# A change to a kernel

A Trainium2 kernel in raw Bass. Each change is traced through the code before it is run; then its result is given, and at the end why.

## The inputs

From the reference program:

~~~python
kernel_name = 'mk_adaln_attn_ffn_d1_seqx_r8_9c1aa7'
~~~

The reference program's inputs, by name, type and shape:

~~~text
x: float32 [128, 32, 512]
itok_B_0_15: int32 [128]
itok_B_0_23: int32 [128]
L0_cond_weights: float32 [16, 32, 32]
L0_attn_w_qa: float32 [512, 192]
L0_attn_g_qa: float32 [192]
L0_attn_w_qb: float32 [192, 6144]
L0_attn_w_kva: float32 [512, 128]
L0_attn_g_kva: float32 [64]
L0_attn_w_kvb: float32 [64, 8192]
L0_attn_w_o: float32 [4096, 512]
L0_cond2_W: float32 [512, 512]
L0_cond2_b: float32 [512]
L0_cond2_lora_As: float32 [32, 512, 16]
L0_cond2_lora_Bs: float32 [32, 16, 512]
L0_ffn_qweight: int32 [64, 512]
L0_ffn_scales: float16 [4, 512]
L0_ffn_qzeros: int32 [4, 64]
L0_ffn_g_idx: int32 [512]
L0_ffn_bias: float16 [512]
~~~

## The kernel

This version passes the check below. Parts that the changes do not touch are left out, as marked.

~~~python
from contextlib import ExitStack
import concourse.bass as bass
from concourse import mybir
F32 = mybir.dt.float32
F32R = mybir.dt.float32r
F16 = mybir.dt.float16
I32 = mybir.dt.int32
ALU = mybir.AluOpType
ACT = mybir.ActivationFunctionType
AX = mybir.AxisListType
P = 128
B, S, D = 128, 32, 512
NTOK = B * S
NT = NTOK // P
BT = P // S
KB = D // P
NH, QR, KVR, RD, ND, VD = 32, 192, 64, 64, 128, 128
QK = RD + ND
HR = RD // 2
QA = QR + KVR + RD
QR1 = QR - P
EPS = 1e-6
CT = 256
NC = NTOK // CT
HH = NH // 2
R = 16
NSLOT = 32
GROUPS = 4
def with_bcast(ap, n):
    return ap.unsqueeze(2).to_broadcast([ap.shape[0], ap.shape[1], n])
def wait_for(eng, sem, count):
    if not (isinstance(count, int) and count <= 0):
        eng.wait_ge(sem, count)
def prepare(nc, t, w, scratch):
    FJ = [(0, P), (P, QR1), (QR, P)]
    NS = NT // 2
    STEPS = 4
    QC, KC = 4 * QK, 4 * (ND + VD)
    FOLD = NH * RD
    with ExitStack() as ctx:
        sb = lambda name, shape, dt=F32: ctx.enter_context(nc.sbuf_tensor(name, shape, dt))
        ps = lambda name, shape: ctx.enter_context(nc.psum_tensor(name, shape, F32))
        sem = lambda name: ctx.enter_context(nc.semaphore(name))
        ident = sb("ident_p", [P, P])
# ... lines 45 to 73 left out
        z_ps = ps("z_ps", [P, 2, 4, P])
        fold_ps = ps("fold_ps", [P, 2, 4, RD])
        out_ps = ps("out_ps", [P, D])
        const_in = sem("p_const_in")
# ... lines 78 to 113 left out
        block = ctx.enter_context(nc.Block())
# ... lines 115 to 124 left out
        def heads_of(n, j):
            return 2 * n + (j - 1) // 2, (j - 1) // 2 % 2, 2 * ((j - 1) % 2)
# ... lines 127 to 140 left out
            def load_x(n, j):
                i = STEPS * n + j
                wait_for(sp, mixed, 2 * (i - 1))
                sp.dma_start(x_in[j % 2][:, :, :], x_rows[bass.ds(i * 2 * P, 2 * P), :].rearrange("(n p) d -> p n d", p=P))\
                    .then_inc(x_loaded[j % 2], 16)
            def store(i):
                cols = bass.ds(i * 2 * P, 2 * P)
                sp.wait_ge(zt_copied, i + 1)
                pair = lambda a: a.rearrange("p t n -> p (t n)")
                sp.dma_start(scratch["kc"][cols, :].rearrange("(t p) r -> p t r", p=P), z[:, :, QR:QR + KVR])\
                    .then_inc(z_stored, 16)
                sp.dma_start(scratch["q_t0"][:, cols], pair(zt[:, 0, :, :])).then_inc(z_stored, 16)
                sp.dma_start(scratch["q_t1"][:, cols], pair(zt[0:QR1, 1, :, :])).then_inc(z_stored, 16)
                sp.dma_start(scratch["k_t"][:, cols], pair(zt[:, 2, :, :])).then_inc(z_stored, 16)
            def step(n, j):
                load_x(n, j)
                if j % 2 == 0:
                    group(2 * n + j // 2, j // 2)
                if not isinstance(n, int) or j >= 2:
                    store(STEPS * n + j - 2)
                if j % 2 == 0:
                    output_rows(2 * n + j // 2, j // 2)
# ... lines 163 to 186 left out
        def _(pool):
            for i in range(2):
                nc.gpsimd.memset(mix[i][:, :, :], 0.0).then_inc(mix_zero, 1)
            pool.wait_ge(mix_zero, 2)
            pool.wait_ge(const_in, 80)
            def step(n, j):
                i = STEPS * n + j
                wait_for(pool, mixed, 2 * (i - 1))
                for tl in range(2):
                    for b in range(BT):
                        c = pool.value_load(cond[0:1, bass.ds(i * 2 * BT + tl * BT + b, 1)], min_val=0, max_val=15)
                        rows = slice(b * S, (b + 1) * S)
                        ins = nc.gpsimd.tensor_copy(mix[j % 2][rows, tl:tl + 1, rows], cond_w[rows, bass.ds(c, 1), :])
                ins.then_inc(mix_built, 1)
            run(pool, step)
# ... lines 202 to 259 left out
            def step(n, j):
                i = STEPS * n + j
                first = isinstance(n, int) and j == 0
                pe.wait_ge(x_loaded[j % 2], 16 * (2 * n + j // 2 + 1))
                pe.wait_ge(mix_built, i + 1)
                mix_tile(i, j, 0)
                mix_tile(i, j, 1)
                if not isinstance(n, int) or j >= 2:
                    fold(n if j else n - 1, (j - 1) % STEPS)
                if first:
                    pe.wait_ge(wa_hi_done, 1)
                    pe.wait_ge(wa_lo_done, 1)
                    project(i, 0)
                    project(i, 1)
                    pe.wait_ge(tab_in, 32)
                else:
                    turn_tokens(i - 1)
                    turn_head(n, j, 0)
                    project(i, 0)
                    turn_head(n, j, 1)
                    project(i, 1)
# ... lines 281 to 391 left out
        def _(dve):
# ... lines 393 to 421 left out
            def fold_lo(g):
                dve.wait_ge(nope_hi, g + 1)
                fv = fold_ps[:, :, :, :].rearrange("p a h r -> p a (h r)")
                cols = bass.ds(FOLD + g * 256, 256)
                lo(w["w0_lo"][:, cols], fv[:, 0, :], w["w0_hi"][:, cols])
                lo(w["w1"][64:128, cols], fv[64:128, 1, :], hi_tmp[64:128, 1, :]).then_inc(nope_done, 1)
            def out_low(m):
                dve.wait_ge(out_hi, m + 1)
                lo(w["n_lo"][:, bass.ds(m, 1), :], out_ps[:, :].unsqueeze(1), w["n_hi"][:, bass.ds(m, 1), :])\
                    .then_inc(out_lo, 1)
# ... lines 432 to 457 left out
            def step(n, j):
                i = STEPS * n + j
                at = lambda k: not isinstance(n, int) or j >= k
                split_y(i, 0)
                split_y(i, 1)
                if j % 2 == 0 and at(2):
                    scale_group(2 * n + j // 2, j // 2, n)
                if at(2):
                    out_low(i - 2)
                if at(3) and j % 2 == 1:
                    fold_lo(2 * n + (j - 3) // 2)
                key_parts(i, 0)
                key_parts(i, 1)
                invert_and_rotate(i)
                if j % 2 == 0 and at(2):
                    rope_lo(2 * n + j // 2, j // 2)
                if not at(1):
                    scale_group(0, 0, 0)
                    rope_lo(0, 0)
            run(dve, step)
            out_low(NS - 2)
            out_low(NS - 1)
            fold_lo(NH // 4 - 1)
def attend(nc, t, w, scratch):
    CTL, CB = CT // P, CT // S
    HW = HH * S
    with ExitStack() as ctx:
        sb = lambda name, shape, dt=F32: ctx.enter_context(nc.sbuf_tensor(name, shape, dt))
        ps = lambda name, shape: ctx.enter_context(nc.psum_tensor(name, shape, F32))
        sem = lambda name: ctx.enter_context(nc.semaphore(name))
# ... lines 488 to 537 left out
        block = ctx.enter_context(nc.Block())
        x_rows = t["x"].rearrange("b s n -> (b s) n")
        @block.sync
        def _(sp):
            sp.dma_start(tab[:, :, :, :], t["rope_features"]).then_inc(tab_in, 16)
            def x_slice(rows, c):
                return rows[bass.ds(c * CT, CT), :].rearrange("(n p) d -> p n d", p=P)
            def load_queries(c, first):
                cols = bass.ds(c * CT, CT)
                if not first:
                    sp.wait_ge(q_lo_done, 2 * c)
                    sp.wait_ge(q_hi_done, 2 * c)
                sp.dma_start(q_in[:, 0, :], scratch["q_t0"][:, cols]).then_inc(q_loaded, 16)
                sp.dma_start(q_in[0:64, 1, :], scratch["q_t1"][:, cols]).then_inc(q_loaded, 16)
                sp.dma_start(q_in[64:128, 1, :], scratch["q_t1"][:, cols]).then_inc(q_loaded, 16)
                if not first:
                    sp.wait_ge(scored, 2 * c)
                sp.dma_start(keys[:, 0, :], scratch["k_t"][:, cols]).then_inc(keys_loaded, 16)
                sp.dma_start(keys[64:128, 1, :], scratch["k_t"][0:64, cols]).then_inc(keys_loaded, 16)
                sp.dma_start(keys[0:64, 1, :], scratch["k_t"][64:128, cols]).then_inc(keys_loaded, 16)
            def load_latents(c, first):
                cols = bass.ds(c * CT, CT)
                if first:
                    sp.wait_ge(kc_zero, 1)
                else:
                    sp.wait_ge(c_bank, 8 * c)
                for b in range(BT):
                    src = scratch["kc"][cols, :].rearrange("(n p) r -> p n r", p=P)[b * S:(b + 1) * S, :, :]
                    sp.dma_start(kc_pad[b * S:(b + 1) * S, :, b, :], src).then_inc(kc_loaded, 16)
            def place(c, hf, first):
                u = 2 * c + hf
                sp.wait_ge(rope_added, 4 * u + 4)
                if not first:
                    sp.wait_ge(scored, u)
                for h in range(4):
                    for x in range(2):
                        row = (64 if h % 2 == 0 else 0) + HR * x
                        sp.dma_start(heads[row:row + HR, h:HH:4, :], rot[HR * h:HR * h + HR, x, :, :])\
                            .then_inc(rope_placed, 16)
            def store(c):
                sp.wait_ge(x_added, c + 1)
                sp.dma_start(x_slice(scratch["x1"], c), x_out[:, :, :]).then_inc(x_stored, 16)
            def load_x(c):
                sp.dma_start(x_in[:, :, :], x_slice(x_rows, c)).then_inc(x_loaded, 16)
            load_queries(0, True)
            place(0, 0, True)
            load_latents(0, True)
            place(0, 1, False)
# ... lines 586 to 594 left out
                place(c, 0, False)
                load_latents(c, False)
                place(c, 1, False)
            store(NC - 2)
            load_x(NC - 1)
            store(NC - 1)
            sp.wait_ge(x_stored, 16 * NC)
# ... lines 602 to 694 left out
        def _(act):
            def split_q(c, first):
                act.wait_ge(q_loaded, 48 * (c + 1))
                if not first:
                    act.wait_ge(q_bank, 16 * c)
                for j in range(2):
                    nc.scalar.activation(q_split[:, 2 * j, :], q_in[:, j, :], ACT.Copy).then_inc(q_hi_done, 1)
            def nope(c, hf, first):
                u = 2 * c + hf
                if not first:
                    act.wait_ge(scored, u)
                for g in range(4):
                    act.wait_ge(q_bank, 8 * u + 2 * g + 2)
                    bank = banks[(2 * g + 1) % 4]
                    nc.scalar.activation(heads[0:64, 4 * g:4 * g + 3:2, :], bank[0:64, :, :], ACT.Copy)
                    nc.scalar.activation(heads[64:128, 4 * g + 1:4 * g + 4:2, :], bank[64:128, :, :], ACT.Copy)\
                        .then_inc(nope_copied, 1)
            def weighed_hi(c, hf):
                u = 2 * c + hf
                for k in range(4):
                    act.wait_ge(c_bank, 4 * u + k + 1)
                    dst = c_hi[:, :, 64 * k:64 * k + 64].rearrange("p j (b s) -> p b j s", b=2)
                    nc.scalar.activation(dst, weighed(k), ACT.Copy).then_inc(c_hi_done, 1)
            def exps(c, hf):
                act.wait_ge(shifted, 2 * c + hf + 1)
                nc.scalar.activation(soft[:, :], soft[:, :], ACT.Exp).then_inc(exped, 1)
            split_q(0, True)
            nope(0, 0, True)
            exps(0, 0)
            nope(0, 1, False)
            weighed_hi(0, 0)
            exps(0, 1)
            with act.Fori(1, NC) as c:
                split_q(c, False)
                nope(c, 0, False)
                weighed_hi(c - 1, 1)
                exps(c, 0)
                nope(c, 1, False)
                weighed_hi(c, 0)
                exps(c, 1)
            weighed_hi(NC - 1, 1)
        @block.gpsimd
        def _(pool):
            nc.gpsimd.memset(kc_pad[:, :, :, :], 0.0).then_inc(kc_zero, 1)
            def add(c, hf, first):
                u = 2 * c + hf
                for g in range(4):
                    pool.wait_ge(rope_scaled, 4 * u + g + 1)
                    if g == 0 and not first:
                        pool.wait_ge(rope_placed, 128 * u)
                    nc.gpsimd.tensor_tensor(rot[:, :, g, :], rot_a[g % 2][:, :, :], rot_b[g % 2][:, :, :],
                                            ALU.add).then_inc(rope_added, 1)
            add(0, 0, True)
            add(0, 1, False)
            with pool.Fori(1, NC) as c:
                add(c, 0, False)
                add(c, 1, False)
        @block.vector
        def _(dve):
# ... lines 754 to 792 left out
            def weighed_lo(c, hf):
                u = 2 * c + hf
                for k in range(4):
                    dve.wait_ge(c_hi_done, 4 * u + k + 1)
                    view = lambda a: a[:, :, 64 * k:64 * k + 64].rearrange("p j (b s) -> p b j s", b=2)
                    nc.vector.tensor_tensor(view(c_lo), weighed(k), view(c_hi).bitcast(F32),
                                            ALU.subtract).then_inc(c_lo_done, 1)
            def residual(c, first):
                dve.wait_ge(out_done, 4 * c + 4)
                dve.wait_ge(x_loaded, 16 * (c + 1))
                if not first:
                    dve.wait_ge(x_stored, 16 * c)
                nc.vector.tensor_tensor(x_out[:, :, :], o_ps[:, :, :], x_in[:, :, :], ALU.add).then_inc(x_added, 1)
            def chunk(c, first_residual):
                split_q(c)
# ... lines 808 to 829 left out
def ffn_weights(nc, t, f, scratch):
    HP = P // 2
    with ExitStack() as ctx:
        sb = lambda name, shape, dt=F32: ctx.enter_context(nc.sbuf_tensor(name, shape, dt))
        ps = lambda name, shape: ctx.enter_context(nc.psum_tensor(name, shape, F32))
        sem = lambda name: ctx.enter_context(nc.semaphore(name))
        w_raw = sb("w_raw", [P, 4, D])
        w_hi = sb("w_hi", [P, 4, D], F32R)
        w_lo = sb("w_lo", [P, 4, D], F32R)
        b_raw = sb("b_raw", [P, 4])
        b_row = sb("b_row", [P, D])
        bias = sb("bias", [P, D], F16)
        packed = sb("packed", [P, D], I32)
        w_int = sb("w_int", [P, D], I32)
        centred = sb("centred", [P, D])
        w_half = sb("w_half", [P, 4, D], F16)
        wf = sb("wf", [P, 4, D], F32R)
        zeros_packed = sb("zeros_packed", [GROUPS, D // 8], I32)
        zeros_int = sb("zeros_int", [GROUPS, D], I32)
        zeros_f = sb("zeros_f", [GROUPS, D])
        scales_h = sb("scales_h", [GROUPS, D], F16)
        scales_f = sb("scales_f", [GROUPS, D])
        g_idx = sb("g_idx", [GROUPS, D], I32)
        g_f = sb("g_f", [GROUPS, D])
        group_no = sb("group_no", [GROUPS, 1])
        pick = sb("pick", [GROUPS, 4, P])
        lora_b = sb("lora_b", [P, 4, D])
        lora_bp = sb("lora_bp", [P, 4, D])
        bt_hi = sb("bt_hi", [P, 4, 4, P], F32R)
        bt_lo = sb("bt_lo", [P, 4, 4, P], F32R)
        b_out = sb("b_out", [P, 4, D])
        z_ps = [ps(f"z_ps{i}", [P, D]) for i in range(2)]
        sc_ps = [ps(f"sc_ps{i}", [P, D]) for i in range(2)]
        turn_ps = [ps(f"bt_ps{i}", [P, 4, P]) for i in range(2)]
        mul_ps = [ps(f"mul_ps{i}", [P, D]) for i in range(2)]
        loads = sem("f_loads")
        unpack = sem("unpack")
        zs_done = sem("zs_done")
        picked = sem("picked")
        spread = sem("spread")
        dq = sem("dq")
        wf_done = sem("wf_done")
        w_hi_done = sem("w_hi_done")
        w_lo_done = sem("w_lo_done")
# ... lines 874 to 880 left out
        bias_done = sem("bias_done")
        b_stored = sem("b_stored")
        block = ctx.enter_context(nc.Block())
        NLOAD = 15
        @block.sync
        def _(sp):
            wv = t["L0_cond2_W"].rearrange("(kk jh j) i -> jh kk j i", jh=2, j=4)
            bv = t["L0_cond2_b"].rearrange("(kk jh j) -> jh kk j", jh=2, j=4)
            for jh in range(2):
                rows = slice(jh * HP, (jh + 1) * HP)
                sp.dma_start(packed[rows, :], t["L0_ffn_qweight"]).then_inc(loads, 16)
                sp.dma_start(w_raw[rows, :, :], wv[jh]).then_inc(loads, 16)
                sp.dma_start(b_raw[rows, :], bv[jh]).then_inc(loads, 16)
            sp.dma_start(zeros_packed[:, :], t["L0_ffn_qzeros"]).then_inc(loads, 16)
            sp.dma_start(scales_h[:, :], t["L0_ffn_scales"]).then_inc(loads, 16)
            for g in range(GROUPS):
                sp.dma_start(g_idx[g:g + 1, :], t["L0_ffn_g_idx"].rearrange("(a k) -> a k", a=1)).then_inc(loads, 16)
            sp.dma_start(bias[64:65, :], t["L0_ffn_bias"].rearrange("(a n) -> a n", a=1)).then_inc(loads, 16)
            sp.dma_start(group_no[:, :], t["group_numbers"]).then_inc(loads, 16)
            sp.dma_start(lora_b[:, :, :], t["L0_cond2_lora_Bs"].rearrange("(m s) r o -> (s r) m o", m=4))\
                .then_inc(loads, 16)
            for m in range(4):
                sp.wait_ge(mul_copied, 5 + m + 1)
                sp.dma_start(scratch["lora_bf"][m * P:(m + 1) * P, :], b_out[:, m, :]).then_inc(b_stored, 16)
            sp.wait_ge(b_stored, 64)
        @block.vector
        def _(dve):
            dve.wait_ge(loads, 16 * NLOAD)
            zv = zeros_int[:, :].rearrange("g (m j) -> g m j", j=8)
            for j in range(8):
                ins = nc.vector.tensor_scalar(zv[:, :, j], zeros_packed[:, :], 4 * j, 15, ALU.logical_shift_right,
                                              ALU.bitwise_and)
            ins.then_inc(unpack, 1)
            dve.wait_ge(unpack, 1)
            nc.vector.tensor_scalar(zeros_f[:, :], zeros_int[:, :], 1.0, None, ALU.add)
            nc.vector.tensor_copy(scales_f[:, :], scales_h[:, :])
            nc.vector.tensor_copy(g_f[:, :], g_idx[:, :]).then_inc(zs_done, 1)
            dve.wait_ge(zs_done, 1)
            gv = g_f[:, :].rearrange("g (kk jh j) -> g j jh kk", jh=2, j=4)
            for j in range(4):
                ins = nc.vector.tensor_scalar(pick[:, j, :].rearrange("g (jh kk) -> g jh kk", jh=2), gv[:, j, :, :],
                                              group_no[:, 0:1], None, ALU.is_equal)
            ins.then_inc(picked, 1)
            for j in range(4):
                for jh in range(2):
                    rows = slice(jh * HP, (jh + 1) * HP)
                    if j > 0 and jh == 0:
                        dve.wait_ge(dq, 3 * j)
                    ins = nc.vector.tensor_scalar(w_int[rows, :], packed[rows, :], 4 * (4 * jh + j), 15,
                                                  ALU.logical_shift_right, ALU.bitwise_and)
                ins.then_inc(dq, 1)
                dve.wait_ge(spread, j + 1)
                dve.wait_ge(dq, 3 * j + 1)
                nc.vector.tensor_tensor(centred[:, :], w_int[:, :], z_ps[j % 2][:, :], ALU.subtract).then_inc(dq, 1)
                dve.wait_ge(dq, 3 * j + 2)
                nc.vector.tensor_tensor(w_half[:, j, :], centred[:, :], sc_ps[j % 2][:, :], ALU.mult).then_inc(dq, 1)
                dve.wait_ge(dq, 3 * j + 3)
                nc.vector.tensor_copy(wf[:, j, :], w_half[:, j, :]).then_inc(wf_done, 1)
            dve.wait_ge(w_hi_done, 1)
            nc.vector.tensor_tensor(w_lo[:, :, :], w_raw[:, :, :], w_hi[:, :, :].bitcast(F32), ALU.subtract)\
                .then_inc(w_lo_done, 1)
            for m in range(4):
                dve.wait_ge(bt_hi_done, m + 1)
                nc.vector.tensor_tensor(bt_lo[:, m, :, :], turn_ps[m % 2][:, :, :], bt_hi[:, m, :, :].bitcast(F32),
                                        ALU.subtract).then_inc(bt_lo_done, 1)
            for k in range(4):
                dve.wait_ge(c_hi_done, k + 1)
                nc.vector.tensor_tensor(f["c_lo"][:, k, :], mul_ps[k % 2][:, :], f["c_hi"][:, k, :].bitcast(F32),
                                        ALU.subtract).then_inc(mul_copied, 1)
            dve.wait_ge(mul_done, 5)
            nc.vector.tensor_tensor(b_row[64:65, :], mul_ps[0][64:65, :], bias[64:65, :], ALU.add).then_inc(mul_copied, 1)
            dve.wait_ge(mul_copied, 5)
            dve.wait_ge(f["rows_zero"], 6)
            for q in range(4):
                ins = nc.vector.tensor_copy(f["b_rows"][q][64:65, :], b_row[64:65, :])
            ins.then_inc(bias_done, 1)
            for m in range(4):
                dve.wait_ge(mul_done, 6 + m)
                nc.vector.tensor_copy(b_out[:, m, :], mul_ps[(m + 1) % 2][:, :]).then_inc(mul_copied, 1)
        @block.scalar
        def _(act):
            act.wait_ge(loads, 16 * NLOAD)
            nc.scalar.activation(w_hi[:, :, :], w_raw[:, :, :], ACT.Copy).then_inc(w_hi_done, 1)
            for m in range(4):
                nc.scalar.activation(lora_bp[:, m, :].rearrange("s (j jh kk) -> s j jh kk", j=4, jh=2),
                                     lora_b[:, m, :].rearrange("s (kk jh j) -> s j jh kk", jh=2, j=4), ACT.Copy)\
                    .then_inc(b_ordered, 1)
            for m in range(4):
                act.wait_ge(bt_turned, m + 1)
                nc.scalar.activation(bt_hi[:, m, :, :], turn_ps[m % 2][:, :, :], ACT.Copy).then_inc(bt_hi_done, 1)
            for k in range(4):
                act.wait_ge(mul_done, k + 1)
                nc.scalar.activation(f["c_hi"][:, k, :], mul_ps[k % 2][:, :], ACT.Copy).then_inc(c_hi_done, 1)
        @block.gpsimd
        def _(pool):
            for q in range(4):
                nc.gpsimd.memset(f["b_rows"][q][64:128, :], 0.0).then_inc(f["rows_zero"], 1)
            for q in range(2):
                nc.gpsimd.memset(f["h_t"][q][64:128, :], 0.0).then_inc(f["rows_zero"], 1)
            pool.wait_ge(f["rows_zero"], 6)
            for q in range(2):
                nc.gpsimd.memset(f["h_t"][q][64:65, :], 1.0).then_inc(f["rows_zero"], 1)
        @block.tensor
        def _(pe):
            pe.wait_ge(loads, 16 * NLOAD)
            pe.wait_ge(f["ident_in"], 16)
            pe.wait_ge(picked, 1)
            for j in range(4):
                if j >= 2:
                    pe.wait_ge(dq, 3 * (j - 1))
                pe.matmul(z_ps[j % 2][:, :], pick[:, j, :], zeros_f[:, :], start=True, stop=True)
                pe.matmul(sc_ps[j % 2][:, :], pick[:, j, :], scales_f[:, :], start=True, stop=True).then_inc(spread, 1)
            for m in range(4):
                if m >= 2:
                    pe.wait_ge(bt_lo_done, m - 1)
                pe.wait_ge(b_ordered, m + 1)
                for j in range(4):
                    mm = pe.transpose(turn_ps[m % 2][:, j, :], lora_bp[:, m, j * P:(j + 1) * P], f["ident"][:, :])
                mm.then_inc(bt_turned, 1)
            pe.wait_ge(wf_done, 4)
            pe.wait_ge(w_lo_done, 1)
            for k in range(4):
                if k >= 2:
                    pe.wait_ge(mul_copied, k - 1)
                for j in range(4):
                    pe.matmul(mul_ps[k % 2][:, :], w_hi[:, j, k::4], wf[:, j, :], start=(j == 0), stop=False)
                    mm = pe.matmul(mul_ps[k % 2][:, :], w_lo[:, j, k::4], wf[:, j, :], start=False, stop=(j == 3))
                mm.then_inc(mul_done, 1)
            pe.wait_ge(mul_copied, 3)
            for j in range(4):
                mm = pe.matmul(mul_ps[0][64:65, :], b_raw[:, j:j + 1], wf[:, j, :].bitcast(F32), start=(j == 0), stop=(j == 3))
            mm.then_inc(mul_done, 1)
            pe.wait_ge(bt_lo_done, 4)
            for m in range(4):
                pe.wait_ge(mul_copied, m + 4)
                for j in range(4):
                    pe.matmul(mul_ps[(m + 1) % 2][:, :], bt_hi[:, m, j, :], wf[:, j, :], start=(j == 0), stop=False)
                    mm = pe.matmul(mul_ps[(m + 1) % 2][:, :], bt_lo[:, m, j, :], wf[:, j, :], start=False, stop=(j == 3))
                mm.then_inc(mul_done, 1)
def feed_forward(nc, t, f, scratch, out):
    RING = 4
    with ExitStack() as ctx:
        sb = lambda name, shape, dt=F32: ctx.enter_context(nc.sbuf_tensor(name, shape, dt))
        ps = lambda name, shape: ctx.enter_context(nc.psum_tensor(name, shape, F32))
        sem = lambda name: ctx.enter_context(nc.semaphore(name))
        slots = sb("slots", [1, B], I32)
        mask = sb("mask", [64, P])
        x1 = [sb(f"x1_{i}", [P, D]) for i in range(RING)]
        adapters = sb("adapters", [P, NSLOT, KB * R])
        lora_a = [sb(f"lora_a{i}", [P, KB, BT, R]) for i in range(2)]
        y = [sb(f"y_{i}", [P, D]) for i in range(RING)]
        xt = [sb(f"xt{i}", [P, KB, P]) for i in range(2)]
        xt_hi = [sb(f"xt_hi{i}", [P, KB, P], F32R) for i in range(2)]
        xt_lo = [sb(f"xt_lo{i}", [P, KB, P], F32R) for i in range(2)]
        xt_ps = [ps(f"xt_ps{i}", [P, KB, P]) for i in range(2)]
        h_ps = [ps(f"h_ps{i}", [P, P]) for i in range(2)]
        f_ps = [ps(f"f_ps{i}", [P, D]) for i in range(2)]
        const_in = sem("ff_const_in")
        adapters_in = sem("adapters_in")
        x1_in = [sem(f"x1_in{i}") for i in range(RING)]
        b_rows_in = [sem(f"b_rows_in{i}") for i in range(RING)]
        x1_turned = sem("x1_turned")
        xt_copied = sem("xt_copied")
# ... lines 1044 to 1050 left out
        y_out = [sem(f"y_out{i}") for i in range(RING)]
        block = ctx.enter_context(nc.Block())
        out_rows = out.rearrange("b s n -> (b s) n")
        @block.sync
        def _(sp):
            sp.dma_start(slots[:, :], t["itok_B_0_23"].rearrange("(a b) -> a b", a=1)).then_inc(const_in, 16)
            sp.dma_start(mask[:, :], t["adapter_mask"]).then_inc(const_in, 16)
            sp.dma_start(adapters[:, :, :], t["L0_cond2_lora_As"].rearrange("s (p k) r -> p s (k r)", k=KB))\
                .then_inc(adapters_in, 16)
            sp.wait_ge(const_in, 32)
            def gather(n, q):
                for b in range(BT):
                    s = sp.value_load(slots[0:1, bass.ds(n * BT + b, 1)], min_val=0, max_val=NSLOT - 1)
                    sp.dma_start(f["b_rows"][q][b * R:(b + 1) * R, :], scratch["lora_bf"][bass.ds(s * R, R), :])\
                        .then_inc(b_rows_in[q], 16)
            for q in range(RING):
                gather(q, q)
            with sp.Fori(1, NT // RING) as i:
                for q in range(RING):
                    sp.wait_ge(f_done, RING * i + q - RING + 1)
                    gather(RING * i + q, q)
        @block.gpsimd
        def _(pool):
            pool.wait_ge(const_in, 32)
            pool.wait_ge(adapters_in, 16)
            def select(n, q, first):
                p = q % 2
                if not (first and q < 2):
                    pool.wait_ge(h_done, n - 1)
                for b in range(BT):
                    s = pool.value_load(slots[0:1, bass.ds(n * BT + b, 1)], min_val=0, max_val=NSLOT - 1)
                    ins = nc.gpsimd.tensor_copy(lora_a[p][:, :, b, :].unsqueeze(1),
                                                adapters[:, bass.ds(s, 1), :].rearrange("p s (k r) -> p s k r", k=KB))
                ins.then_inc(a_ordered, 1)
            for q in range(RING):
                select(q, q, True)
            with pool.Fori(1, NT // RING) as i:
                for q in range(RING):
                    select(RING * i + q, q, False)
        @block.tensor
        def _(pe):
            pe.wait_ge(const_in, 32)
            def turn(i, q, first):
                n = RING * i + q
                pe.wait_ge(x1_in[q], 16 * (i + 1))
                if not (first and q < 2):
                    pe.wait_ge(xt_copied, n - 1)
                xv = x1[q][:, :].rearrange("p (m k) -> p k m", k=KB)
                for k in range(KB):
                    mm = pe.transpose(xt_ps[q % 2][:, k, :], xv[:, k, :], f["ident"][:, :])
                mm.then_inc(x1_turned, 1)
            def layer(i, q, first):
                n, p = RING * i + q, q % 2
                pe.wait_ge(xt_lo_done, n + 1)
                pe.wait_ge(xt_hi_done, n + 1)
                if not (first and q < 2):
                    pe.wait_ge(y_done, n - 1)
                pe.wait_ge(a_ordered, n + 1)
                for k in range(KB):
                    mm = pe.matmul(h_ps[p][0:64, :], lora_a[p][:, k, :, :], xt[p][:, k, :], start=(k == 0), stop=(k == KB - 1))
                mm.then_inc(h_done, 1)
                for k in range(KB):
                    pe.matmul(f_ps[p][:, :], xt_hi[p][:, k, :], f["c_hi"][:, k, :], start=(k == 0), stop=False)
                    pe.matmul(f_ps[p][:, :], xt_hi[p][:, k, :], f["c_lo"][:, k, :], start=False, stop=False)
                    pe.matmul(f_ps[p][:, :], xt_lo[p][:, k, :], f["c_hi"][:, k, :], start=False, stop=False)
                pe.wait_ge(h_masked, n + 1)
                pe.wait_ge(b_rows_in[q], 64 * (i + 1))
                pe.matmul(f_ps[p][:, :], f["h_t"][p][:, :], f["b_rows"][q][:, :], start=False, stop=True).then_inc(f_done, 1)
            turn(0, 0, True)
            for q in range(1, RING):
                turn(0, q, True)
                layer(0, q - 1, True)
            with pe.Fori(1, NT // RING) as i:
                for q in range(RING):
                    turn(i, q, False)
                    layer(i if q else i - 1, (q - 1) % RING, False)
            layer(NT // RING - 1, RING - 1, False)
        @block.scalar
        def _(act):
            def step(i, q, first):
                n, p = RING * i + q, q % 2
                act.wait_ge(x1_turned, n + 1)
                if not (first and q < 2):
                    act.wait_ge(f_done, n - 1)
                nc.scalar.activation(xt[p][:, :, :], xt_ps[p][:, :, :], ACT.Copy).then_inc(xt_copied, 1)
                act.wait_ge(xt_copied, n + 1)
                nc.scalar.activation(xt_hi[p][:, :, :], xt[p][:, :, :], ACT.Copy).then_inc(xt_hi_done, 1)
            def load(n, q):
                act.dma_start(x1[q][:, :], scratch["x1"][bass.ds(n * P, P), :]).then_inc(x1_in[q], 16)
            def store(n, q):
                act.wait_ge(y_done, n + 1)
                act.dma_start(out_rows[bass.ds(n * P, P), :], y[q][:, :]).then_inc(y_out[q], 16)
            for q in range(RING):
                load(q, q)
            for q in range(RING):
                step(0, q, True)
                if q >= 2:
                    store(q - 2, q - 2)
                    load(q - 2 + RING, q - 2)
            with act.Fori(1, NT // RING - 1) as i:
                for q in range(RING):
                    n = RING * i + q
                    step(i, q, False)
                    store(n - 2, (q - 2) % RING)
                    load(n - 2 + RING, (q - 2) % RING)
            last = NT // RING - 1
            for q in range(RING):
                n = NT - RING + q
                step(last, q, False)
                store(n - 2, (q - 2) % RING)
                if q < 2:
                    load(n - 2 + RING, (q - 2) % RING)
            for n in range(NT - 2, NT):
                store(n, n % RING)
            for q in range(RING):
                act.wait_ge(y_out[q], 16 * (NT // RING))
        @block.vector
        def _(dve):
            def split(n, p, first):
                dve.wait_ge(xt_hi_done, n + 1)
                if not first:
                    dve.wait_ge(f_done, n - 1)
                nc.vector.tensor_tensor(xt_lo[p][:, :, :], xt[p][:, :, :], xt_hi[p][:, :, :].bitcast(F32), ALU.subtract)\
                    .then_inc(xt_lo_done, 1)
            def keep_own(i, q, first):
                n, p = RING * i + q, q % 2
                dve.wait_ge(h_done, n + 1)
                if not (first and q < 2):
                    dve.wait_ge(f_done, n - 1)
                nc.vector.tensor_tensor(f["h_t"][p][0:64, :], h_ps[p][0:64, :], mask[:, :], ALU.mult).then_inc(h_masked, 1)
            def finish(i, q, first):
                n, p = RING * i + q, q % 2
                dve.wait_ge(f_done, n + 1)
                if not first:
                    dve.wait_ge(y_out[q], 16 * i)
                nc.vector.tensor_tensor(y[q][:, :], f_ps[p][:, :], x1[q][:, :], ALU.add).then_inc(y_done, 1)
            dve.wait_ge(const_in, 32)
            split(0, 0, True)
            for q in range(RING):
                keep_own(0, q, True)
                split(q + 1, (q + 1) % 2, q + 1 < 2)
                finish(0, q, True)
            with dve.Fori(1, NT // RING - 1) as i:
                for q in range(RING):
                    keep_own(i, q, False)
                    split(RING * i + q + 1, (q + 1) % 2, False)
                    finish(i, q, False)
            last = NT // RING - 1
            for q in range(RING):
                keep_own(last, q, False)
                if q < RING - 1:
                    split(RING * last + q + 1, (q + 1) % 2, False)
                finish(last, q, False)
def build(nc, t, out):
    dram = lambda name, shape: nc.dram_tensor(name, shape, F32).ap()
    scratch = {
        "q_t0": dram("s_q_t0", [P, NTOK]), "q_t1": dram("s_q_t1", [QR1, NTOK]), "k_t": dram("s_k_t", [P, NTOK]),
        "kc": dram("s_kc", [NTOK, KVR]), "x1": dram("s_x1", [NTOK, D]), "lora_bf": dram("s_lora_bf", [NSLOT * R, D]),
    }
    with ExitStack() as ctx:
        sb = lambda name, shape, dt=F32R: ctx.enter_context(nc.sbuf_tensor(name, shape, dt))
        w = {
            "w0_hi": sb("w0_hi", [P, 4096]), "w0_lo": sb("w0_lo", [P, 4096]), "w1": sb("w1", [P, 4096]),
            "n_hi": sb("n_hi", [P, NH // 2, D]), "n_lo": sb("n_lo", [P, NH // 2, D]),
        }
        prepare(nc, t, w, scratch)
        attend(nc, t, w, scratch)
    with ExitStack() as ctx:
        sb = lambda name, shape, dt=F32: ctx.enter_context(nc.sbuf_tensor(name, shape, dt))
        f = {
            "c_hi": sb("fc_hi", [P, KB, D], F32R), "c_lo": sb("fc_lo", [P, KB, D], F32R),
            "b_rows": [sb(f"b_rows{i}", [P, D]) for i in range(4)],
            "h_t": [sb(f"h_t{i}", [P, P]) for i in range(2)],
            "ident": sb("ident_f", [P, P]),
            "ident_in": ctx.enter_context(nc.semaphore("ident_in")),
            "rows_zero": ctx.enter_context(nc.semaphore("rows_zero")),
        }
        with nc.Block() as block:
            @block.sync
            def _(sp):
                sp.dma_start(f["ident"][:, :], t["identity"]).then_inc(f["ident_in"], 16)
                sp.wait_ge(f["ident_in"], 16)
        ffn_weights(nc, t, f, scratch)
        feed_forward(nc, t, f, scratch, out)
def kernel(**inputs):
# ... lines 1236 to 1244 left out
    arrays["rope_tokens"] = np.ascontiguousarray(np.tile(by_token, (BT, 1, 1)))
    by_feature = np.stack([np.stack([cos.T, sin.T], 1), np.stack([-sin.T, cos.T], 1)], 1)
    arrays["rope_features"] = np.ascontiguousarray(np.tile(by_feature, (4, 1, 1, CT // S)))
# ... lines 1248 to 1250 left out
    t = {name: nc.dram_tensor(f"in_{name}", a.shape, mybir.dt.from_np(a.dtype), kind="ExternalInput").ap()
         for name, a in arrays.items()}
    out = nc.dram_tensor("out_0", (B, S, D), F32, kind="ExternalOutput").ap()
# ... lines 1254 to 1257 left out
~~~

## The check

Each version is built for the chip and then run in the instruction-level simulator with its race detector on. The run must end, and the outputs must be finite and agree with the reference within bounds. A version can fail by a data race, a semaphore race, a deadlock, NaN or inf, wrong values, a read of memory that it has not written, or a refusal by the build. The simulator fills memory that was never written with NaN and refuses most reads of bytes that still belong to an earlier tile.

## Change 1, to the kernel above

~~~diff
--- before.py
+++ after.py
@@ -26,6 +26,8 @@
 R = 16
 NSLOT = 32
 GROUPS = 4
+RING = 4
+F_LOADS = 13
 def with_bcast(ap, n):
     return ap.unsqueeze(2).to_broadcast([ap.shape[0], ap.shape[1], n])
 def wait_for(eng, sem, count):
@@ -478,7 +480,7 @@
             out_low(NS - 2)
             out_low(NS - 1)
             fold_lo(NH // 4 - 1)
-def attend(nc, t, w, scratch):
+def attend(nc, t, w, scratch, f):
     CTL, CB = CT // P, CT // S
     HW = HH * S
     with ExitStack() as ctx:
@@ -579,6 +581,21 @@
                 sp.dma_start(x_slice(scratch["x1"], c), x_out[:, :, :]).then_inc(x_stored, 16)
             def load_x(c):
                 sp.dma_start(x_in[:, :, :], x_slice(x_rows, c)).then_inc(x_loaded, 16)
+            def load_ffn_weights(sp):
+                half = P // 2
+                bv = t["L0_cond2_b"].rearrange("(kk jh j) -> jh kk j", jh=2, j=4)
+                for jh in range(2):
+                    rows = slice(jh * half, (jh + 1) * half)
+                    sp.dma_start(f["packed"][rows, :], t["L0_ffn_qweight"]).then_inc(f["raw_in"], 16)
+                    sp.dma_start(f["b_raw"][rows, :], bv[jh]).then_inc(f["raw_in"], 16)
+                sp.dma_start(f["zeros_packed"][:, :], t["L0_ffn_qzeros"]).then_inc(f["raw_in"], 16)
+                sp.dma_start(f["scales"][:, :], t["L0_ffn_scales"]).then_inc(f["raw_in"], 16)
+                for g in range(GROUPS):
+                    sp.dma_start(f["g_idx"][g:g + 1, :], t["L0_ffn_g_idx"].rearrange("(a k) -> a k", a=1))\
+                        .then_inc(f["raw_in"], 16)
+                sp.dma_start(f["bias"][64:65, :], t["L0_ffn_bias"].rearrange("(a n) -> a n", a=1)).then_inc(f["raw_in"], 16)
+                sp.dma_start(f["group_no"][:, :], t["group_numbers"]).then_inc(f["raw_in"], 16)
+                sp.dma_start(f["ident"][:, :], t["identity"]).then_inc(f["raw_in"], 16)
             load_queries(0, True)
             place(0, 0, True)
             load_latents(0, True)
@@ -595,6 +612,7 @@
                 place(c, 0, False)
                 load_latents(c, False)
                 place(c, 1, False)
+            load_ffn_weights(sp)
             store(NC - 2)
             load_x(NC - 1)
             store(NC - 1)
@@ -836,23 +854,15 @@
         w_raw = sb("w_raw", [P, 4, D])
         w_hi = sb("w_hi", [P, 4, D], F32R)
         w_lo = sb("w_lo", [P, 4, D], F32R)
-        b_raw = sb("b_raw", [P, 4])
         b_row = sb("b_row", [P, D])
-        bias = sb("bias", [P, D], F16)
-        packed = sb("packed", [P, D], I32)
         w_int = sb("w_int", [P, D], I32)
         centred = sb("centred", [P, D])
         w_half = sb("w_half", [P, 4, D], F16)
         wf = sb("wf", [P, 4, D], F32R)
-        zeros_packed = sb("zeros_packed", [GROUPS, D // 8], I32)
         zeros_int = sb("zeros_int", [GROUPS, D], I32)
-        zeros_f = sb("zeros_f", [GROUPS, D])
-        scales_h = sb("scales_h", [GROUPS, D], F16)
-        scales_f = sb("scales_f", [GROUPS, D])
-        g_idx = sb("g_idx", [GROUPS, D], I32)
+        zeros = sb("zeros", [GROUPS, D], F16)
         g_f = sb("g_f", [GROUPS, D])
-        group_no = sb("group_no", [GROUPS, 1])
-        pick = sb("pick", [GROUPS, 4, P])
+        pick = sb("pick", [GROUPS, 4, P], F16)
         lora_b = sb("lora_b", [P, 4, D])
         lora_bp = sb("lora_bp", [P, 4, D])
         bt_hi = sb("bt_hi", [P, 4, 4, P], F32R)
@@ -862,7 +872,8 @@
         sc_ps = [ps(f"sc_ps{i}", [P, D]) for i in range(2)]
         turn_ps = [ps(f"bt_ps{i}", [P, 4, P]) for i in range(2)]
         mul_ps = [ps(f"mul_ps{i}", [P, D]) for i in range(2)]
-        loads = sem("f_loads")
+        w_in = sem("w_in")
+        lora_in = sem("lora_in")
         unpack = sem("unpack")
         zs_done = sem("zs_done")
         picked = sem("picked")
@@ -881,45 +892,41 @@
         bias_done = sem("bias_done")
         b_stored = sem("b_stored")
         block = ctx.enter_context(nc.Block())
-        NLOAD = 15
+        packed, b_raw, bias = f["packed"], f["b_raw"], f["bias"]
+        x1_rows = scratch["x1"]
         @block.sync
         def _(sp):
             wv = t["L0_cond2_W"].rearrange("(kk jh j) i -> jh kk j i", jh=2, j=4)
-            bv = t["L0_cond2_b"].rearrange("(kk jh j) -> jh kk j", jh=2, j=4)
             for jh in range(2):
-                rows = slice(jh * HP, (jh + 1) * HP)
-                sp.dma_start(packed[rows, :], t["L0_ffn_qweight"]).then_inc(loads, 16)
-                sp.dma_start(w_raw[rows, :, :], wv[jh]).then_inc(loads, 16)
-                sp.dma_start(b_raw[rows, :], bv[jh]).then_inc(loads, 16)
-            sp.dma_start(zeros_packed[:, :], t["L0_ffn_qzeros"]).then_inc(loads, 16)
-            sp.dma_start(scales_h[:, :], t["L0_ffn_scales"]).then_inc(loads, 16)
-            for g in range(GROUPS):
-                sp.dma_start(g_idx[g:g + 1, :], t["L0_ffn_g_idx"].rearrange("(a k) -> a k", a=1)).then_inc(loads, 16)
-            sp.dma_start(bias[64:65, :], t["L0_ffn_bias"].rearrange("(a n) -> a n", a=1)).then_inc(loads, 16)
-            sp.dma_start(group_no[:, :], t["group_numbers"]).then_inc(loads, 16)
+                sp.dma_start(w_raw[jh * HP:(jh + 1) * HP, :, :], wv[jh]).then_inc(w_in, 16)
             sp.dma_start(lora_b[:, :, :], t["L0_cond2_lora_Bs"].rearrange("(m s) r o -> (s r) m o", m=4))\
-                .then_inc(loads, 16)
+                .then_inc(lora_in, 16)
+            sp.dma_start(f["slots"][:, :], t["itok_B_0_23"].rearrange("(a b) -> a b", a=1)).then_inc(f["const_in"], 16)
+            sp.dma_start(f["mask"][:, :], t["adapter_mask"]).then_inc(f["const_in"], 16)
+            sp.dma_start(f["adapters"][:, :, :], t["L0_cond2_lora_As"].rearrange("s (p k) r -> p s (k r)", k=KB))\
+                .then_inc(f["const_in"], 16)
+            for q in range(RING):
+                sp.dma_start(f["x1"][q][:, :], x1_rows[q * P:(q + 1) * P, :]).then_inc(f["x1_in"][q], 16)
             for m in range(4):
                 sp.wait_ge(mul_copied, 5 + m + 1)
                 sp.dma_start(scratch["lora_bf"][m * P:(m + 1) * P, :], b_out[:, m, :]).then_inc(b_stored, 16)
             sp.wait_ge(b_stored, 64)
         @block.vector
         def _(dve):
-            dve.wait_ge(loads, 16 * NLOAD)
+            dve.wait_ge(f["raw_in"], 16 * F_LOADS)
             zv = zeros_int[:, :].rearrange("g (m j) -> g m j", j=8)
             for j in range(8):
-                ins = nc.vector.tensor_scalar(zv[:, :, j], zeros_packed[:, :], 4 * j, 15, ALU.logical_shift_right,
+                ins = nc.vector.tensor_scalar(zv[:, :, j], f["zeros_packed"][:, :], 4 * j, 15, ALU.logical_shift_right,
                                               ALU.bitwise_and)
             ins.then_inc(unpack, 1)
             dve.wait_ge(unpack, 1)
-            nc.vector.tensor_scalar(zeros_f[:, :], zeros_int[:, :], 1.0, None, ALU.add)
-            nc.vector.tensor_copy(scales_f[:, :], scales_h[:, :])
-            nc.vector.tensor_copy(g_f[:, :], g_idx[:, :]).then_inc(zs_done, 1)
+            nc.vector.tensor_scalar(zeros[:, :], zeros_int[:, :], 1.0, None, ALU.add)
+            nc.vector.tensor_copy(g_f[:, :], f["g_idx"][:, :]).then_inc(zs_done, 1)
             dve.wait_ge(zs_done, 1)
             gv = g_f[:, :].rearrange("g (kk jh j) -> g j jh kk", jh=2, j=4)
             for j in range(4):
                 ins = nc.vector.tensor_scalar(pick[:, j, :].rearrange("g (jh kk) -> g jh kk", jh=2), gv[:, j, :, :],
-                                              group_no[:, 0:1], None, ALU.is_equal)
+                                              f["group_no"][:, 0:1], None, ALU.is_equal)
             ins.then_inc(picked, 1)
             for j in range(4):
                 for jh in range(2):
@@ -936,9 +943,6 @@
                 nc.vector.tensor_tensor(w_half[:, j, :], centred[:, :], sc_ps[j % 2][:, :], ALU.mult).then_inc(dq, 1)
                 dve.wait_ge(dq, 3 * j + 3)
                 nc.vector.tensor_copy(wf[:, j, :], w_half[:, j, :]).then_inc(wf_done, 1)
-            dve.wait_ge(w_hi_done, 1)
-            nc.vector.tensor_tensor(w_lo[:, :, :], w_raw[:, :, :], w_hi[:, :, :].bitcast(F32), ALU.subtract)\
-                .then_inc(w_lo_done, 1)
             for m in range(4):
                 dve.wait_ge(bt_hi_done, m + 1)
                 nc.vector.tensor_tensor(bt_lo[:, m, :, :], turn_ps[m % 2][:, :, :], bt_hi[:, m, :, :].bitcast(F32),
@@ -959,8 +963,10 @@
                 nc.vector.tensor_copy(b_out[:, m, :], mul_ps[(m + 1) % 2][:, :]).then_inc(mul_copied, 1)
         @block.scalar
         def _(act):
-            act.wait_ge(loads, 16 * NLOAD)
+            act.wait_ge(f["raw_in"], 16 * F_LOADS)
+            act.wait_ge(w_in, 32)
             nc.scalar.activation(w_hi[:, :, :], w_raw[:, :, :], ACT.Copy).then_inc(w_hi_done, 1)
+            act.wait_ge(lora_in, 16)
             for m in range(4):
                 nc.scalar.activation(lora_bp[:, m, :].rearrange("s (j jh kk) -> s j jh kk", j=4, jh=2),
                                      lora_b[:, m, :].rearrange("s (kk jh j) -> s j jh kk", jh=2, j=4), ACT.Copy)\
@@ -980,16 +986,19 @@
             pool.wait_ge(f["rows_zero"], 6)
             for q in range(2):
                 nc.gpsimd.memset(f["h_t"][q][64:65, :], 1.0).then_inc(f["rows_zero"], 1)
+            pool.wait_ge(f["rows_zero"], 8)
+            pool.wait_ge(w_hi_done, 1)
+            nc.gpsimd.tensor_tensor(w_lo[:, :, :], w_raw[:, :, :], w_hi[:, :, :].bitcast(F32), ALU.subtract)\
+                .then_inc(w_lo_done, 1)
         @block.tensor
         def _(pe):
-            pe.wait_ge(loads, 16 * NLOAD)
-            pe.wait_ge(f["ident_in"], 16)
+            pe.wait_ge(f["raw_in"], 16 * F_LOADS)
             pe.wait_ge(picked, 1)
             for j in range(4):
                 if j >= 2:
                     pe.wait_ge(dq, 3 * (j - 1))
-                pe.matmul(z_ps[j % 2][:, :], pick[:, j, :], zeros_f[:, :], start=True, stop=True)
-                pe.matmul(sc_ps[j % 2][:, :], pick[:, j, :], scales_f[:, :], start=True, stop=True).then_inc(spread, 1)
+                pe.matmul(z_ps[j % 2][:, :], pick[:, j, :], zeros[:, :], start=True, stop=True)
+                pe.matmul(sc_ps[j % 2][:, :], pick[:, j, :], f["scales"][:, :], start=True, stop=True).then_inc(spread, 1)
             for m in range(4):
                 if m >= 2:
                     pe.wait_ge(bt_lo_done, m - 1)
@@ -1018,15 +1027,10 @@
                     mm = pe.matmul(mul_ps[(m + 1) % 2][:, :], bt_lo[:, m, j, :], wf[:, j, :], start=False, stop=(j == 3))
                 mm.then_inc(mul_done, 1)
 def feed_forward(nc, t, f, scratch, out):
-    RING = 4
     with ExitStack() as ctx:
         sb = lambda name, shape, dt=F32: ctx.enter_context(nc.sbuf_tensor(name, shape, dt))
         ps = lambda name, shape: ctx.enter_context(nc.psum_tensor(name, shape, F32))
         sem = lambda name: ctx.enter_context(nc.semaphore(name))
-        slots = sb("slots", [1, B], I32)
-        mask = sb("mask", [64, P])
-        x1 = [sb(f"x1_{i}", [P, D]) for i in range(RING)]
-        adapters = sb("adapters", [P, NSLOT, KB * R])
         lora_a = [sb(f"lora_a{i}", [P, KB, BT, R]) for i in range(2)]
         y = [sb(f"y_{i}", [P, D]) for i in range(RING)]
         xt = [sb(f"xt{i}", [P, KB, P]) for i in range(2)]
@@ -1035,9 +1039,6 @@
         xt_ps = [ps(f"xt_ps{i}", [P, KB, P]) for i in range(2)]
         h_ps = [ps(f"h_ps{i}", [P, P]) for i in range(2)]
         f_ps = [ps(f"f_ps{i}", [P, D]) for i in range(2)]
-        const_in = sem("ff_const_in")
-        adapters_in = sem("adapters_in")
-        x1_in = [sem(f"x1_in{i}") for i in range(RING)]
         b_rows_in = [sem(f"b_rows_in{i}") for i in range(RING)]
         x1_turned = sem("x1_turned")
         xt_copied = sem("xt_copied")
@@ -1051,13 +1052,11 @@
         y_out = [sem(f"y_out{i}") for i in range(RING)]
         block = ctx.enter_context(nc.Block())
         out_rows = out.rearrange("b s n -> (b s) n")
+        slots, mask, x1, adapters = f["slots"], f["mask"], f["x1"], f["adapters"]
+        const_in, x1_in = f["const_in"], f["x1_in"]
         @block.sync
         def _(sp):
-            sp.dma_start(slots[:, :], t["itok_B_0_23"].rearrange("(a b) -> a b", a=1)).then_inc(const_in, 16)
-            sp.dma_start(mask[:, :], t["adapter_mask"]).then_inc(const_in, 16)
-            sp.dma_start(adapters[:, :, :], t["L0_cond2_lora_As"].rearrange("s (p k) r -> p s (k r)", k=KB))\
-                .then_inc(adapters_in, 16)
-            sp.wait_ge(const_in, 32)
+            sp.wait_ge(const_in, 48)
             def gather(n, q):
                 for b in range(BT):
                     s = sp.value_load(slots[0:1, bass.ds(n * BT + b, 1)], min_val=0, max_val=NSLOT - 1)
@@ -1071,8 +1070,7 @@
                     gather(RING * i + q, q)
         @block.gpsimd
         def _(pool):
-            pool.wait_ge(const_in, 32)
-            pool.wait_ge(adapters_in, 16)
+            pool.wait_ge(const_in, 48)
             def select(n, q, first):
                 p = q % 2
                 if not (first and q < 2):
@@ -1089,7 +1087,7 @@
                     select(RING * i + q, q, False)
         @block.tensor
         def _(pe):
-            pe.wait_ge(const_in, 32)
+            pe.wait_ge(const_in, 48)
             def turn(i, q, first):
                 n = RING * i + q
                 pe.wait_ge(x1_in[q], 16 * (i + 1))
@@ -1141,8 +1139,6 @@
                 act.wait_ge(y_done, n + 1)
                 act.dma_start(out_rows[bass.ds(n * P, P), :], y[q][:, :]).then_inc(y_out[q], 16)
             for q in range(RING):
-                load(q, q)
-            for q in range(RING):
                 step(0, q, True)
                 if q >= 2:
                     store(q - 2, q - 2)
@@ -1184,7 +1180,7 @@
                 if not first:
                     dve.wait_ge(y_out[q], 16 * i)
                 nc.vector.tensor_tensor(y[q][:, :], f_ps[p][:, :], x1[q][:, :], ALU.add).then_inc(y_done, 1)
-            dve.wait_ge(const_in, 32)
+            dve.wait_ge(const_in, 48)
             split(0, 0, True)
             for q in range(RING):
                 keep_own(0, q, True)
@@ -1207,29 +1203,34 @@
         "q_t0": dram("s_q_t0", [P, NTOK]), "q_t1": dram("s_q_t1", [QR1, NTOK]), "k_t": dram("s_k_t", [P, NTOK]),
         "kc": dram("s_kc", [NTOK, KVR]), "x1": dram("s_x1", [NTOK, D]), "lora_bf": dram("s_lora_bf", [NSLOT * R, D]),
     }
-    with ExitStack() as ctx:
-        sb = lambda name, shape, dt=F32R: ctx.enter_context(nc.sbuf_tensor(name, shape, dt))
-        w = {
-            "w0_hi": sb("w0_hi", [P, 4096]), "w0_lo": sb("w0_lo", [P, 4096]), "w1": sb("w1", [P, 4096]),
-            "n_hi": sb("n_hi", [P, NH // 2, D]), "n_lo": sb("n_lo", [P, NH // 2, D]),
+    with ExitStack() as outer:
+        raw = lambda name, shape, dt=F32: outer.enter_context(nc.sbuf_tensor(name, shape, dt))
+        sem = lambda name: outer.enter_context(nc.semaphore(name))
+        f = {
+            "packed": raw("packed", [P, D], I32), "b_raw": raw("b_raw", [P, 4]),
+            "zeros_packed": raw("zeros_packed", [GROUPS, D // 8], I32), "scales": raw("scales", [GROUPS, D], F16),
+            "g_idx": raw("g_idx", [GROUPS, D], I32), "bias": raw("bias", [P, D], F16),
+            "group_no": raw("group_no", [GROUPS, 1]), "ident": raw("ident_f", [P, P]), "raw_in": sem("raw_in"),
         }
-        prepare(nc, t, w, scratch)
-        attend(nc, t, w, scratch)
-    with ExitStack() as ctx:
-        sb = lambda name, shape, dt=F32: ctx.enter_context(nc.sbuf_tensor(name, shape, dt))
-        f = {
+        with ExitStack() as ctx:
+            sb = lambda name, shape, dt=F32R: ctx.enter_context(nc.sbuf_tensor(name, shape, dt))
+            w = {
+                "w0_hi": sb("w0_hi", [P, 4096]), "w0_lo": sb("w0_lo", [P, 4096]), "w1": sb("w1", [P, 4096]),
+                "n_hi": sb("n_hi", [P, NH // 2, D]), "n_lo": sb("n_lo", [P, NH // 2, D]),
+            }
+            prepare(nc, t, w, scratch)
+            attend(nc, t, w, scratch, f)
+        sb = lambda name, shape, dt=F32: outer.enter_context(nc.sbuf_tensor(name, shape, dt))
+        f.update({
             "c_hi": sb("fc_hi", [P, KB, D], F32R), "c_lo": sb("fc_lo", [P, KB, D], F32R),
-            "b_rows": [sb(f"b_rows{i}", [P, D]) for i in range(4)],
+            "b_rows": [sb(f"b_rows{i}", [P, D]) for i in range(RING)],
             "h_t": [sb(f"h_t{i}", [P, P]) for i in range(2)],
-            "ident": sb("ident_f", [P, P]),
-            "ident_in": ctx.enter_context(nc.semaphore("ident_in")),
-            "rows_zero": ctx.enter_context(nc.semaphore("rows_zero")),
-        }
-        with nc.Block() as block:
-            @block.sync
-            def _(sp):
-                sp.dma_start(f["ident"][:, :], t["identity"]).then_inc(f["ident_in"], 16)
-                sp.wait_ge(f["ident_in"], 16)
+            "slots": sb("slots", [1, B], I32), "mask": sb("mask", [64, P]),
+            "adapters": sb("adapters", [P, NSLOT, KB * R]),
+            "x1": [sb(f"x1_{i}", [P, D]) for i in range(RING)],
+            "const_in": sem("ff_const_in"), "x1_in": [sem(f"x1_in{i}") for i in range(RING)],
+            "rows_zero": sem("rows_zero"),
+        })
         ffn_weights(nc, t, f, scratch)
         feed_forward(nc, t, f, scratch, out)
 def kernel(**inputs):
~~~

### Trace

1. Hunks in order.
- Globals `RING = 4`, `F_LOADS = 13`; `attend` takes `f`.
- New `load_ffn_weights(sp)`: DMAs into `packed`, `b_raw`, `zeros_packed`, `scales`, `g_idx`, `bias`, `group_no`, `ident`, all on `raw_in`; called on SP before `store(NC - 2)`.
- `ffn_weights`: those tensors except `ident` leave; `zeros` and `pick` become F16; `loads` gives way to `w_in`, `lora_in`.
- SP there loads `w_raw`, `lora_b`, `slots`, `mask`, `adapters` (`const_in`) and `x1[0..3]` (`x1_in[q]`).
- DVE waits on `raw_in`, drops the `scales_f` copy and the `w_lo` subtract; ACT waits on `raw_in`, `w_in`, `lora_in`; Pool takes the `w_lo` subtract; PE waits on `raw_in`, and `z_ps`, `sc_ps` get F16 operands.
- `feed_forward`: first loads removed, `const_in` waits go to 48.
- `build`: raw tensors allocated before `w`; the rest of `f` after; the `ident_in` block removed.

2. Does `raw_in` reach `16 * F_LOADS`? DMAs: jh 0 and 1 give two each (4), `zeros_packed` 5, `scales` 6, four `g_idx` rows 10, `bias` 11, `group_no` 12, `ident` 13. Total 208 = 16 × 13. The Trainium skill, DMA: Bandwidth & Descriptors, warns that DMAs sharing one semaphore can meet a partial wait early. Here every waiter asks for 208, the final value, so only all thirteen completions meet it.

3. Does anything touch the raw tensors during `attend`? They sit in `outer`, allocated before `w`, so they share no bytes with `prepare` or `attend` tensors. The 13 destinations are disjoint (halves of `packed` and `b_raw`, single rows of `g_idx`). SP in `attend` never waits on `raw_in`, but the semaphore and the tensors live in `outer` until the end, and DVE, ACT and PE each wait for 208 before the first read.

4. Space during `prepare` and `attend`. Added per partition: `packed` 2048, `b_raw` 16, `zeros_packed` 256, `scales` 1024, `g_idx` 2048, `bias` 1024, `group_no` 4, `ident` 512: 6932 bytes. `w` holds 3 × 16384 + 2 × 32768 = 114688. The allocations of `prepare` and `attend` are left out, so the total cannot be formed. This stays an open risk. The choice to leave `w_raw` (8192) out of the early loads suggests a tight budget.

5. Space during `ffn_weights`. `f`: 6932, `c_hi` and `c_lo` 16384, `b_rows` 8192, `h_t` 1024, `slots` 512, `mask` 512, `adapters` 32 × 64 × 4 = 8192, `x1` 8192: 49940. Local: eight tensors of 8192 (`w_raw`, `w_hi`, `w_lo`, `wf`, `lora_b`, `lora_bp`, `b_out`, `bt_hi`) plus `bt_lo` 8192, and about 16 KiB of smaller ones. The sum is near 140 KiB, far below 208 KiB. PSUM is unchanged at 8 banks.

6. The removed `ident_in` block. Its waits were SP's `ident_in >= 16` and PE's. `ident` is now the thirteenth `raw_in` DMA, and `pe.wait_ge(f["raw_in"], 16 * F_LOADS)` precedes the transposes in `ffn_weights` and, on the same PE stream, those in `feed_forward`. The block also stood between `attend` and `ffn_weights`. The tensors of `ffn_weights` now reuse bytes freed by `attend` directly after that block. That reuse rests on the block boundary and, for SP's stores out of `x_out`, on `sp.wait_ge(x_stored, 16 * NC)` before it. One boundary remains at that point.

7. `x1[q]` loads read `scratch["x1"]` rows 0..511 on SP. The writer is `store(c)` on SP in `attend`, which ends with `sp.wait_ge(x_stored, 16 * NC)` = 256, on the same sequencer before the loads are issued. Ordered by that line.

8. `x1_in` counts. After `ffn_weights` each holds 16; `turn(0, q)` waits 16. ACT then loads 4 and 5 into slots 0, 1 (q = 2, 3); trip i = 1 loads n + 2 = 6, 7, 8, 9 into slots 2, 3, 0, 1; the last trip loads 30, 31 into slots 2, 3. Each slot gets 8 loads, 128, and `turn(7, q)` waits 16 × 8. These DMAs may still be in flight at the end of the `ffn_weights` block; semaphore and tiles are in `outer`. DVE's `finish` reads `x1[q]` behind `f_done`, which follows PE's wait. The counts agree.

9. `const_in`: three DMAs give 48, and SP, Pool, PE and DVE all wait for 48, the final value. `adapters` is covered for Pool, `slots` for SP and Pool, `mask` for DVE. The name `load` is still used later; `adapters_in` has no remaining use in printed lines.

10. F16 operands. `tensor_scalar(zeros, zeros_int, 1.0, None, ALU.add)` writes 1..16, exact in fp16. `pick` holds 0 or 1 from `is_equal`. The matmul has `pick[:, j, :]` [4, 128] F16 stationary and [4, 512] F16 moving, into an fp32 bank of 512 columns. Each output is one selected value plus zeros, so the result equals the old fp32 one; `scales` already had F16 dtype as `scales_h`, so the DMA does not cast. Is `zeros` finished before PE reads it? It carries no increment itself; the next DVE instruction increments `zs_done`, DVE waits for it, and `picked` follows. The Trainium skill, PSUM — Partial Sum Buffer, states that the VectorE queue is strict FIFO, so `pe.wait_ge(picked, 1)` covers it.

11. ACT: `w_in >= 32` is the total of two `w_raw` halves; `lora_in >= 16` precedes the `lora_bp` copies. Both are final values. DVE reads `bias`, `packed`, `g_idx`, `group_no` after 208; PE reads `b_raw` after 208.

12. The Pool subtract. `pool.wait_ge(f["rows_zero"], 8)`: 4 + 2 + 2 memsets give 8, reachable. `w_hi_done >= 1` follows ACT's copy, which followed `w_in >= 32`, so `w_raw` and `w_hi` are both complete. Operands are SBUF only, so the PSUM ban on GpSimd is not touched. PE's `pe.wait_ge(w_lo_done, 1)` still guards `w_lo`. No cycle: Pool depends on ACT's first instruction only. The output dtype is F32R; whether GpSimd may write float32r the Trainium skill does not say. The printed Pool instructions write `mix`, `rot`, `kc_pad`, whose dtypes are left out, and `b_rows`, `h_t`, `lora_a`, which are F32. This is the second open risk of refusal.

13. DVE without the `w_hi_done` wait: its next instructions read `turn_ps` and `bt_hi` behind `bt_hi_done`, and none reads `w_raw` or `w_hi`. `dve.wait_ge(f["rows_zero"], 6)` is untouched: the third group of increments comes only after Pool's own wait for 6, so the first six are fixed.

14. Weighing. No printed line gives a certain fault: all new waits ask for final counts and each moved read has its wait. Possible refusals, in order of meeting: SBUF space in `prepare` or `attend` with 6932 more bytes, then the F32R output on GpSimd. The riskiest new access is SP's early read of `scratch["x1"]`, closed by `sp.wait_ge(x_stored, 16 * NC)`. The version is expected to pass, with a build refusal as the main alternative.

Verdict before the run: it passes the check (chance of passing: 62 in 100).

### Result

The version passed the check.

## Why change 1 passed

A near version failed with a data race:

~~~text
RaceCondition: Serialization hazard (Pool instruction with Q7 core 0 writing SBUF partitions 64-79 then Pool instruction with Q7 core 4 writing SBUF partitions 64-79): the earlier instruction is Pool instruction #272 and engine Pool is only synchronized with Pool instructions through #270 when the current instruction issues; two Q7 cores both reading, or both writing, the same 16 SBUF partitions at the same time can corrupt data and hang the Pool engine (seen on trn2 hardware). Make the Pool engine wait for the earlier instruction's completion before it issues the current one.
Earlier instruction:
[cut]
~~~

From that version to this one:

~~~diff
--- before.py
+++ after.py
@@ -987,4 +987,5 @@
             for q in range(2):
                 nc.gpsimd.memset(f["h_t"][q][64:65, :], 1.0).then_inc(f["rows_zero"], 1)
+            pool.wait_ge(f["rows_zero"], 8)
             pool.wait_ge(w_hi_done, 1)
             nc.gpsimd.tensor_tensor(w_lo[:, :, :], w_raw[:, :, :], w_hi[:, :, :].bitcast(F32), ALU.subtract)\
~~~

The exposed place is the `w_lo` subtract moved to Pool, directly behind the two memsets of `f["h_t"][q][64:65, :]`. The tensors differ, but the partitions overlap.

Q7 cores are counted from the operand's start partition. A memset starting at 64 puts core 0 on partitions 64-79. The subtract into `w_lo[:, :, :]` starts at 0 and puts core 4 there. The rule comes from the message: two cores both writing the same 16 partitions at once can corrupt data and hang Pool. The Trainium skill, GPSIMD Engine Reference, adds that consecutive Pool instructions are no barrier between cores.

`pool.wait_ge(f["rows_zero"], 8)` closes this. The memsets increment 4 + 2 + 2 = 8 times, so the wait asks for the final count, and both last memsets have completed before the subtract issues.

The near version lacks only that line. `pool.wait_ge(w_hi_done, 1)` follows ScalarE and says nothing about the memsets, so Pool's last wait on itself is `pool.wait_ge(f["rows_zero"], 6)`. The message is cut and its printed part names no tensor, but its numbers fit the code: two Pool instructions, #271 and #272, follow the last synchronized one, #270, as the two memsets follow that wait, and the one added line stands directly before the subtract.

In the original kernel these memsets were Pool's last instructions in that block, so no Pool instruction followed them there. A chip was not run.

The trace in hindsight. Steps 2, 8, 9 and 11 carried the forecast with correct final counts (208, 128, 48, 32 and 16).

Step 12 quoted `pool.wait_ge(f["rows_zero"], 8)` but tested only that 8 is reachable. It never asked what the wait orders, and so missed the two Q7 cores on partitions 64-79. Step 14 therefore named the `scratch["x1"]` read as the riskiest access instead of the Pool subtract.

Step 4 rested on left-out allocations, step 6 on a block boundary, and step 12 left F32R output from GpSimd open. The pass settles the space and the F32R doubt for the build, and the boundary for the simulator's race detector only.

To carry over. When an instruction is moved onto Pool, compare its start partition with that of the preceding Pool instructions, even on unrelated tensors. If different Q7 cores then both write, or both read, the same 16 partitions, check that a wait for the earlier instructions' completion or an explicit drain stands on Pool first.
